# A change to a kernel

A Trainium2 kernel in raw Bass. Each change is traced through the code before it is run; then its result is given, and at the end why.

## The inputs

From the reference program:

~~~python
kernel_name = 'mk_early_fusion_d1_tok_img256_r4_0eaefa'
~~~

The reference program's inputs, by name, type and shape:

~~~text
x: float32 [16, 3, 224, 224]
txt: float32 [16, 32, 64]
L0_tok_W_embed: float32 [192, 64]
L0_tok_b_embed: float32 [64]
L0_tok_W_gcn: float32 [3, 64, 64]
L0_tok_b_gcn: float32 [3, 64]
L0_tok_W_out: float32 [64, 64]
L0_tok_b_out: float32 [64]
L0_tok_edge_index: int32 [2, 3024]
L0_attn_Wqkv: float32 [64, 192]
L0_attn_Wout: float32 [64, 64]
L0_attn_bout: float32 [64]
L0_attn_gamma: float32 [64]
L0_attn_beta: float32 [64]
L0_ffn_gate_w: float32 [64, 16]
L0_ffn_gate_b: float32 [16]
L0_ffn_w1: float32 [16, 64, 128]
L0_ffn_b1: float32 [16, 128]
L0_ffn_w2: float32 [16, 128, 64]
L0_ffn_b2: float32 [16, 64]
L0_ffn_gamma: float32 [64]
L0_ffn_beta: float32 [64]
~~~

## The kernel

This version passes the check below. Parts that the changes do not touch are left out, as marked.

~~~python
from contextlib import ExitStack
import math
import numpy as np
import concourse.bass as bass
from concourse import mybir
from concourse.alu_op_type import AluOpType as ALU
ACT = mybir.ActivationFunctionType
AX = mybir.AxisListType
F32 = mybir.dt.float32
F16 = mybir.dt.float16
BF16 = mybir.dt.bfloat16
I32 = mybir.dt.int32
GRID, PATCH, CH = 28, 8, 3
NODES = GRID * GRID
D = 64
TXT = 32
SEQ = NODES + TXT
IMAGES = 16
PAIRS = IMAGES // 2
HEADS, DH = 8, 8
TB = 112
NB = NODES // TB
TOK = SEQ // HEADS
NC = SEQ // TOK
LASTIMG = NODES - (NC - 1) * TOK
HALF = NODES // 2
RUN = PATCH // 2
KE = 2 * 2 * CH * PATCH
LAYERS = 3
EXPERTS, FF = 16, 128
GROUP = 4 * TOK
TMPS = 3
STEPS = 4 * EXPERTS
UNITS = STEPS // 2
PER = UNITS // 4
RING = 4
QUARTERS = UNITS // 2
TURNS = tuple(t for u in range(UNITS)
              for t in ((("unit", u), ("fold", (u // PER - 1) % 4)) if u % PER == 1 else (("unit", u),)))
REACH = GRID
EPS = 1e-5
SCALE = float(D) ** -0.5
TINY = 2.0 ** -60
HUGE = 3.0e38
def window(t):
    return max(0, TB * t - REACH), min(NODES, TB * (t + 1) + REACH)
GRAPH = (
    ("pixels", "act", 0, 0), ("pixels", "act", 1, 1), ("embed", "pe", 0, 1), ("embed", "pe", 1, 5), ("node_copy", "dve", 0, 8), ("aggregate", "pe", 0, 14),
    ("graph_relu", "act", 0, 22), ("node_mix", "pe", 1, 24), ("node_copy", "dve", 1, 25),
    ("aggregate", "pe", 1, 30), ("graph_relu", "act", 1, 35), ("node_mix", "pe", 2, 37),
    ("node_copy", "dve", 2, 43), ("aggregate", "pe", 2, 49), ("graph_relu", "act", 2, 54),
    ("tokens", "pe", 0, 58), ("tokens_copy", "dve", 0, 58),
)
ATTENTION = (
    ("ln_sum", "dve", 0, 0), ("ln_sub", "dve", 0, 0), ("ln_square", "act", 0, 2), ("ln_var", "dve", 0, 2),
    ("ln_rstd", "pool", 0, 2), ("ln_apply", "dve", 0, 5), ("x1_turn", "pe", 0, 7), ("x1_copy", "act", 0, 9),
    ("keys", "pe", 0, 10), ("keys_max", "dve", 0, 10), ("keys_exp", "act", 0, 14), ("keys_turn", "pe", 0, 14),
    ("keys_copy", "dve", 0, 14), ("kx", "pe", 0, 15), ("kx_copy", "dve", 0, 15), ("kq", "pe", 0, 16),
    ("kq_mask", "dve", 0, 16), ("vkq", "pe", 0, 17), ("vkq_copy", "dve", 0, 18), ("heads", "pe", 0, 19),
    ("heads_copy", "dve", 0, 19), ("heads_copy", "act", 1, 20), ("heads_turn", "pe", 0, 20),
# ... lines 61 to 67 left out
    ("top2_d", "dve", 0, 58), ("gates_turn", "pe", 0, 59), ("gates_copy", "act", 0, 60),
    ("hbeta", "pool", 0, 0), ("f_beta", "pool", 0, 46),
)
FINAL_0 = (
    ("fold", "pe", 0, 19), ("f_add", "dve", 0, 20), ("fold", "pe", 1, 35), ("f_add", "dve", 1, 36),
    ("fold", "pe", 2, 51), ("f_add", "dve", 2, 52),
    ("f_sum", "dve", 0, 36), ("f_sub", "dve", 0, 39), ("f_square", "act", 0, 43), ("f_var", "dve", 0, 45),
    ("f_rstd", "pool", 0, 45), ("f_gamma", "dve", 0, 48), ("f_apply", "dve", 0, 53),
    ("f_residual", "dve", 0, 60),
)
FINAL_1 = (
    ("fold", "pe", 3, 3), ("f_add", "dve", 3, 4), ("f_sum", "dve", 1, 5), ("f_sub", "dve", 1, 11), ("f_square", "act", 1, 15), ("f_var", "dve", 1, 16),
    ("f_rstd", "pool", 1, 18), ("f_gamma", "dve", 1, 19), ("f_apply", "dve", 1, 22),
    ("f_residual", "dve", 1, 28),
)
WEIGHTS = (
    (("gate_parts", "dve", 0, 20), ("fold_matrix", "dve", 0, 30), ("centre", "dve", 0, 35)),
    (("w1_turn", "pe", 0, 0), ("w1_max", "dve", 0, 2), ("w1_scale", "dve", 0, 4), ("w2_scale", "dve", 0, 7),
# ... lines 86 to 88 left out
def build(nc, x, txt, W_embed, b_embed, W_gcn, b_gcn, W_out, b_out, edges, Wqkv, Wout, bout, ga, ba,
          gate_w, gate_b, w1, b1, w2, b2, gf, bf, c_ident, c_iota, c_mask, c_pos, gates_d, out):
    E = edges.shape[1]
    EP = 126
    EC = E // EP
    assert EP * EC == E
    with ExitStack() as ctx:
        def sb(name, shape, dt=F32):
            return ctx.enter_context(nc.sbuf_tensor(name, shape, dt))
        def sem(name):
            return ctx.enter_context(nc.semaphore(name))
        F = ctx.enter_context(nc.psum_tensor("front", [128, 4, 512], F32))
        T = ctx.enter_context(nc.psum_tensor("expert_ps", [128, 4, 512], F32))
        Z, O = T[:, 0:2], T[:, 2:4]
# ... lines 103 to 124 left out
        gf_b = sb("gf_b", [TOK, D])
# ... lines 126 to 140 left out
        fold2 = sb("fold2", [128, D])
# ... lines 142 to 146 left out
        def carve(area, shape, dt=F32):
            n = int(np.prod(shape[1:])) * (4 if dt == F32 else 2) // 4
            v = area[0][0:shape[0], area[1]:area[1] + n]
            area[1] += n
            if dt != F32:
                v = v.bitcast(dt)
            names = "abcde"[:len(shape) - 1]
            return v.rearrange(f"p ({' '.join(names)}) -> p {' '.join(names)}", **dict(zip(names, shape[1:])))
        def over(shape, dt=F32):
            n = int(np.prod(shape[1:])) * (4 if dt == F32 else 2) // 4
            for area in shared:
                if area[1] + n <= area[0].shape[1]:
                    return carve(area, shape, dt)
            alone.append(sb(f"alone_{len(alone)}", shape, dt))
            return alone[-1]
# ... lines 162 to 179 left out
        xt = sb("xt", [KE, GRID, GRID * PATCH])
        px = sb("px", [KE, RUN, NODES])
        w1s = over([128, 2, EXPERTS, FF], F16)
        X = over([TB, NB, 2 * D])
        H = over([128, NODES])
# ... lines 185 to 194 left out
        ET = over([128, NC, TOK])
# ... lines 196 to 210 left out
        hres = over([TOK, 2, NC, 2, D])
        x2T = over([128, 2, 2, SEQ], F16)
        gate = over([TOK, 4, 2, PER, 4])
        hid = over([FF, 4, GROUP])
        gb = over([2 * D, RING, 2, GROUP])
        tmp = over([2 * D, TMPS, GROUP])
        acc = over([2 * D, 2, GROUP])
        ys = over([TOK, NC, D])
        fxc = over([TOK, NC, D])
        fst = sb("fst", [TOK, 5, NC])
        fin = over([TOK, 2, NC, D])
        s_const = sem("const_loaded")
        s_wz = sem("weights_zeroed")
        s_wemb = sem("embedding_loaded")
        s_w = sem("weights_loaded")
# ... lines 226 to 256 left out
        s_cnt = sem("edge_counts")
        s_adj = sem("adjacency")
        s_half = sem("exponent_set")
        s_b2 = sem("expert_biases_turned")
        s_fold2 = sem("fold_matrix_set")
        counts = {
            "x_in": 192, "pixels": 2, "txt_in": 32, "embedded": 2, "mixed": 4, "nodes": 6,
            "aggregated": 6, "graph": 6, "tokens_ps": 2, "tokens": 3, "stat": 7, "centred": 2, "squared": 3,
            "variance": 3, "rstd": 3, "normed": 3, "x1_turned": 2, "x1T_ready": 2, "keys_ps": 1, "kmax": 1,
            "kexp": 1, "keys_turned": 2, "keys_ready": 2, "kx_ps": 1, "kx_ready": 1, "kq_ps": 1, "kq_ready": 2,
            "vkq_ps": 1, "vkq_ready": 1, "heads_ps": 2, "heads_a": 1, "heads_b": 1, "heads_turned": 2,
            "zT_ready": 2, "attn_ps": 2, "attn": 2, "gam": 1, "hbeta": 1, "hres": 1, "x2_parts": 2, "x2_turned": 2, "x2T_ready": 2,
            "logits_ps": 2, "top2": 16, "top2b": 1, "top2_exp": 1, "gates": 5, "gates_turned": 1, "gates_ready": 1, "gates_out": 16,
            "hidden_ps": STEPS, "hidden": STEPS, "spread_0": 128, "spread_1": 128, "spread_2": 128, "spread_3": 128,
            "outputs_ps": UNITS, "gated": UNITS, "added": UNITS - 4,
            "fold_ps": 4, "summed": 4, "f_stat": 6, "f_centred": 2, "f_squared": 2, "f_variance": 2, "f_rstd": 2,
            "f_normed": 2, "f_gamma": 2, "f_beta": 1, "final": 2, "stored": 32,
        }
        sems = {k: sem("s_" + k) for k in counts}
        def after(eng, name, p, k):
            v = p * counts[name] + k
            if isinstance(v, int) and v <= 0:
                return
            eng.wait_ge(sems[name], v)
        def bc(ap, n):
            return ap.unsqueeze(2).to_broadcast([ap.shape[0], ap.shape[1], n])
        def rows(ap, g):
            return ap.unsqueeze(1).to_broadcast([ap.shape[0], g, ap.shape[1]])
        def flat(ap):
            return ap.rearrange("p c b d -> p (c b) d")
        def bank16(i):
            return F[:, i, :].bitcast(F16)
        block = ctx.enter_context(nc.Block())
        @block.sync
        def _(sp):
            def row_bc(dst, src, n):
                return sp.dma_start(dst[0:TOK, :], src.partition_broadcast(TOK))
            sp.dma_start(eidx[:], edges.rearrange("a (p j) -> p a j", j=EC)).then_inc(s_edge, 16)
            for d, s in ((iota, c_iota), (ident, c_ident)):
                sp.dma_start(d[:], s).then_inc(s_const, 16)
            def load_image_part(p, part):
                sh, b, c = part // 6, part // 3 % 2, part % 3
                src = x[bass.ds(2 * p + b, 1)].rearrange("o c (i h) w -> (o c) h i w", h=PATCH)
                r = PATCH * (CH * (2 * sh + b) + c)
                sp.dma_start(xt[r:r + PATCH, :, 0:GRID * PATCH - RUN * sh], src[c, :, :, RUN * sh:]
                             ).then_inc(sems["x_in"], 16)
            sp.wait_ge(s_wz, 1)
            for b in range(2):
# ... lines 305 to 331 left out
            def load_text(p):
                after(sp, "hbeta", p, 0)
                after(sp, "centred", p, 1 - 2)
                for b in range(2):
                    sp.dma_start(hL[LASTIMG:TOK, NC - 1, b, :], txt[bass.ds(2 * p + b, 1)].rearrange("o t d -> (o t) d")
                                 ).then_inc(sems["txt_in"], 16)
            def store(p, b):
                after(sp, "final", p, b + 1)
                sp.dma_start(out[bass.ds(2 * p + b, 1)].rearrange("o (c t) d -> (o t) c d", t=TOK), fin[:, b]
                             ).then_inc(sems["stored"], 16)
            def spread(p, par, k):
                if k < RING:
                    after(sp, "gated", p - 1, UNITS - 2 * RING + 2 * k + 2)
                else:
                    after(sp, "gated", p, 2 * (k - RING) + 2)
                g, u = k // 4, 2 * (k % 4)
                for e in range(2):
                    r = 64 * (g % 2) + 32 * e + 4 * u
                    src = gates_d[par, g // 2, r:r + 8].rearrange("r t -> (r t)")
                    sp.dma_start(gb[D * e:D * (e + 1), k % RING].rearrange("p u t -> p (u t)"),
                                 src.partition_broadcast(D)).then_inc(sems[f"spread_{k % RING}"], 16)
            def body(ahead, front, par, ffn, fpar, tail, last=False):
                if ahead is not None:
                    load_text(ahead)
                    if not last:
                        after(sp, "pixels", ahead, 2)
                for k in range(RING, QUARTERS):
                    if ffn is not None:
                        spread(ffn, fpar, k)
                    if ahead is not None and not last:
                        load_image_part(ahead + 1, k - RING)
                    if tail and k == 11:
                        store(ffn - 1, 1)
                if ffn is not None:
                    store(ffn, 0)
                if front is not None:
                    after(sp, "gates_ready", front, 1)
                    sp.dma_start(gates_d[par].rearrange("b r t -> r b t"), gT[:]).then_inc(sems["gates_out"], 16)
                    after(sp, "gates_out", front, 16)
                    for k in range(RING):
                        spread(front, par, k)
            body(0, None, None, None, None, False)
            body(1, 0, 0, None, None, False)
            body(2, 1, 1, 0, 0, False)
            body(3, 2, 0, 1, 1, True)
            with sp.Fori(0, (PAIRS - 4) // 2 - 1) as i:
                body(2 * i + 4, 2 * i + 3, 1, 2 * i + 2, 0, True)
                body(2 * i + 5, 2 * i + 4, 0, 2 * i + 3, 1, True)
            body(PAIRS - 2, PAIRS - 3, 1, PAIRS - 4, 0, True)
            body(PAIRS - 1, PAIRS - 2, 0, PAIRS - 3, 1, True, last=True)
            body(None, PAIRS - 1, 1, PAIRS - 2, 0, True)
            body(None, None, None, PAIRS - 1, 1, True)
            store(PAIRS - 1, 1)
            sp.wait_ge(sems["stored"], 32 * PAIRS)
        def run(eng, name, front_step, ffn_step, final_step, setup_step=None):
            def put(steps, step, n, p, par):
                for what, where, idx, slot in steps:
                    if where == name and slot == n:
                        step(what, idx, p, par)
            def body(ahead, front, par, ffn, fpar, tail, setup=None):
                for n in range(STEPS):
                    if ffn is not None:
                        ffn_step(ffn, fpar, n)
                    if tail:
                        put(FINAL_1, final_step, n, ffn - 1, 1 - fpar)
                    if ffn is not None:
                        put(FINAL_0, final_step, n, ffn, fpar)
                    if front is not None:
                        put(ATTENTION, front_step, n, front, par)
                    if ahead is not None:
                        put(GRAPH[4:] if setup == 0 else GRAPH, front_step, n, ahead, par)
                    if setup is not None:
                        put(WEIGHTS[setup], setup_step, n, 0, 0)
            body(0, None, None, None, None, False, setup=0)
            body(1, 0, 0, None, None, False, setup=1)
            body(2, 1, 1, 0, 0, False)
            body(3, 2, 0, 1, 1, True)
            with eng.Fori(0, (PAIRS - 4) // 2) as i:
                body(2 * i + 4, 2 * i + 3, 1, 2 * i + 2, 0, True)
                body(2 * i + 5, 2 * i + 4, 0, 2 * i + 3, 1, True)
            body(None, PAIRS - 1, 1, PAIRS - 2, 0, True)
            body(None, None, None, PAIRS - 1, 1, True)
            for n in range(STEPS):
                put(FINAL_1, final_step, n, PAIRS - 1, 1)
        NW = 2 * 7 + 8
        @block.tensor
        def _(pe):
            mm, tr = pe.matmul, pe.transpose
            def embed(p, idx):
                after(pe, "pixels", p, idx + 1)
                if idx == 0:
                    after(pe, "tokens", p, 0)
                for t in range(4 * idx, min(4 * idx + 4, NB)):
                    for w in range(RUN):
                        m = mm(F[0:TB, idx, 128 * (t % 4):128 * (t % 4 + 1)], px[:, w, TB * t:TB * (t + 1)],
                               wemb[:, w, :], start=(w == 0), stop=(w == RUN - 1))
                m.then_inc(sems["embedded"], 1)
            pe.wait_ge(s_oned, 2)
            for j in range(EC):
# ... lines 431 to 461 left out
            def count(q, t, n0, n1, inc):
                if q >= 4:
                    pe.wait_ge(s_adj, inc * (q - 3))
                bank = (Z if q % 4 < 2 else O)[0:TB, q % 2, :]
                s0, s1 = max(n0, TB * t), min(n1, TB * (t + 1))
                for j in range(EC):
                    m = mm(bank[:, 0:n1 - n0], hot[:, 0, j, TB * t:TB * (t + 1)], hot[:, 1, j, n0:n1],
                           start=(j == 0), stop=(j == EC - 1), skip_group_check=True)
                    if j == 0 and s0 < s1:
                        mm(bank[:, s0 - n0:s1 - n0], identb[:], identb[:, s0 - TB * t:s1 - TB * t],
                           start=False, stop=False, skip_group_check=True)
                m.then_inc(s_cnt, inc)
# ... lines 474 to 486 left out
            def setup_step(what, idx, p, par):
                if what == "w1_turn":
                    pe.wait_ge(s_adj, 2 * NB)
                    for e in range(EXPERTS):
                        t = tr(Z[:, e // 8, D * (e % 8):D * (e % 8 + 1)], w1n[:, e, :], ident[0:D, 0:D])
                    t.then_inc(s_w1t, 1)
                elif what == "w1_back":
                    pe.wait_ge(s_w1c, 6)
                    for e in range(EXPERTS):
                        dst = (O if idx == 0 else Z)[:, e // 8, :].bitcast(F16)
                        t = tr(dst[:, FF * (e % 8):FF * (e % 8 + 1)], w1T[:, idx, e].rearrange("f u k -> f (u k)"),
                               ident16[:])
                    t.then_inc(s_w1p, 1)
            def front_step(what, idx, p, par):
                if what == "embed":
                    embed(p, idx)
                elif what == "node_mix":
                    after(pe, "graph", p, 2 * idx)
                    for t in range(NB):
                        m = mm(F[0:TB, t // 4, 128 * (t % 4):128 * (t % 4 + 1)], H[:, TB * t:TB * (t + 1)],
                               wg[:, idx, :], start=True, stop=True)
                        if t in (3, 6):
                            m.then_inc(sems["mixed"], 1)
                elif what == "aggregate":
                    after(pe, "nodes", p, 2 * idx + 2)
# ... lines 512 to 610 left out
            def hidden(p, par, n):
                g, e = divmod(n, EXPERTS)
                if n == 0:
                    after(pe, "x2T_ready", p, 2)
                    if isinstance(p, int) and p == 0:
                        pe.wait_ge(s_w1s, 2)
                after(pe, "hidden", p, n - 1)
                for part in range(2):
                    m = mm(Z[:, n % 2, 0:GROUP], w1s[:, part, e, :],
                           x2T[:, par, g // 2, GROUP * (g % 2):GROUP * (g % 2 + 1)],
                           start=(part == 0), stop=(part == 1))
                m.then_inc(sems["hidden_ps"], 1)
            def bank_free(p, turn):
                kind, k = TURNS[(turn - 2) % len(TURNS)]
                q = p if turn >= 2 else p - 1
                if kind == "unit":
                    after(pe, "gated", q, k + 1)
                else:
                    after(pe, "summed", q - 1 if k == 3 else q, k + 1)
# ... lines 630 to 645 left out
                               hid[:, (n - 1 + e) % 4, TOK * c:TOK * (c + 1)], start=True, stop=True)
                m.then_inc(sems["outputs_ps"], 1)
            def final_step(what, g, p, par):
                if what == "fold":
                    turn = TURNS.index(("fold", g))
                    if isinstance(p, int) and p == 0 and g == 0:
                        pe.wait_ge(s_fold2, 1)
                    after(pe, "added", p, 7 * (g + 1))
                    if not (isinstance(p, int) and p == PAIRS - 1 and g == 3):
                        bank_free(p if g < 3 else p + 1, turn)
                    for c in range(4):
                        m = mm(O[0:TOK, turn % 2, D * c:D * (c + 1)], acc[:, g % 2, TOK * c:TOK * (c + 1)], fold2[:],
                               start=True, stop=True)
                    m.then_inc(sems["fold_ps"], 1)
            run(pe, "pe", front_step, ffn_step, final_step, setup_step)
        @block.scalar
        def _(act):
            act.wait_ge(s_wemb, 16 * 9)
            act.activation(pos, pos, ACT.Identity, bias=bemb[:]).then_inc(s_posb, 1)
            act.wait_ge(s_fold_ps, 1)
            act.copy(wembT.rearrange("p w k -> p (w k)"), F[:, 0, 0:KE * RUN]).then_inc(s_fold, 1)
            act.wait_ge(s_fold_ps, 2)
            act.copy(wemb[:].rearrange("p w d -> p (w d)"), F[0:KE, 1, :]).then_inc(s_fold, 1)
            act.wait_ge(s_posx_ps, 1)
            for h, k in ((0, 4), (1, 3)):
                act.copy(posx[:, 4 * h:4 * h + k, :].rearrange("p t d -> p (t d)"), Z[0:TB, h, 0:128 * k]
                         ).then_inc(s_posx, 1)
            def pixels(p, idx):
                if idx == 0:
                    after(act, "x_in", p, 192)
                after(act, "embedded", p, idx - 1)
                n = slice(4 * TB * idx, min(4 * TB * (idx + 1), NODES))
                act.copy(px[:, :, n], xt[:].rearrange("p i (j w) -> p w (i j)", w=PATCH)[:, 0:RUN, n]
                         ).then_inc(sems["pixels"], 1)
            pixels(0, 0)
            pixels(0, 1)
            act.wait_ge(s_dinv_ps, 1)
            act.copy(dinv[:, 0:4 * TB], F[0:TB, 2, 0:4 * TB]).then_inc(s_dinv, 1)
            act.copy(dinv[:, 4 * TB:], F[0:TB, 3, 0:3 * TB]).then_inc(s_dinv, 1)
            act.wait_ge(s_wcopy, 2)
            def setup_step(what, idx, p, par):
                if what == "w1_out":
                    act.wait_ge(s_w1p, idx + 1)
                    act.copy(w1s[:, idx].rearrange("p (h e) f -> p h (e f)", h=2), (Z if idx else O)[:].bitcast(F16)
                             ).then_inc(s_w1s, 1)
            def front_step(what, idx, p, par):
                if what == "pixels":
                    pixels(p, idx)
# ... lines 694 to 698 left out
                elif what == "ln_square":
                    after(act, *(("centred", p, 1), ("attn", p, 2), ("centred", p, 2))[idx])
                    act.activation(sq[:], xc[:], ACT.Square).then_inc(sems["squared"], 1)
                elif what == "x1_copy":
                    for h in range(2):
# ... lines 704 to 721 left out
                elif what == "x2_copy":
                    for b in range(2):
                        after(act, "x2_turned", p, b + 1)
                        act.copy(x2T[:, par, b, :], bank16(2 + b)[:, 0:SEQ]).then_inc(sems["x2T_ready"], 1)
                elif what == "gates_copy":
                    after(act, "gates_turned", p, 1)
                    after(act, "gates_out", p, 0)
                    act.copy(gT[:].rearrange("p b t -> p (b t)"), F[:, 2, 0:2 * TOK]).then_inc(sems["gates_ready"], 1)
                elif what == "top2_exp":
                    after(act, "top2", p, 10)
                    act.activation(tv[:, 5], tv[:, 4], ACT.Exp).then_inc(sems["top2_exp"], 1)
            def ffn_step(p, par, n):
                if isinstance(p, int) and p == 0 and n == 0:
                    act.wait_ge(s_wcopy, 4)
                after(act, "hidden_ps", p, n + 1)
                after(act, "outputs_ps", p, n // 2 - 1)
                act.activation(hid[:, n % 4, :], Z[:, n % 2, 0:GROUP], ACT.Relu,
                               bias=b1s[:, n % EXPERTS:n % EXPERTS + 1]).then_inc(sems["hidden"], 1)
            def final_step(what, b, p, par):
                if what == "f_square":
                    after(act, "f_centred", p, b + 1)
                    after(act, "stored", p, 0)
                    act.activation(fin[:, b], fxc[:], ACT.Square).then_inc(sems["f_squared"], 1)
            run(act, "act", front_step, ffn_step, final_step, setup_step)
        @block.vector
        def _(dve):
            tt, ts, cp = dve.tensor_tensor, dve.tensor_scalar, dve.tensor_copy
            dve.wait_ge(s_edge, 16)
            cp(ef[:], eidx[:]).then_inc(s_ef, 1)
# ... lines 751 to 755 left out
            def one_hots(a, j0, j1):
                for j in range(j0, j1):
                    m = ts(hot[:, a, j, :], iota16[0:EP, :], ef[:, a, j:j + 1], None, ALU.is_equal)
                    if a == 1:
                        m.then_inc(s_dst, 1)
                return m
# ... lines 762 to 768 left out
            for h, k in ((0, 4), (1, 3)):
                tt(ddiag[:, 4 * h:4 * h + k, :], O[0:TB, h, 0:TB * k].rearrange("p (t m) -> p t m", m=TB),
                   rows(ident[0:TB, 0:TB], k), ALU.mult).then_inc(s_diag, 1)
            dve.wait_ge(s_diag, 2)
            dve.tensor_reduce(degc[:], ddiag, AX.X, ALU.add).then_inc(s_diag, 1)
            dve.wait_ge(s_diag, 3)
            ts(degc[:], degc[:], 1.0, None, ALU.add).then_inc(s_deg, 1)
            one_hots(0, 3, 12)
            dve.wait_ge(s_reachT, 1)
            dve.tensor_reduce(far_max[:], F[0:1, 2, 0:EP], AX.X, ALU.max).then_inc(s_reach, 1)
            dve.wait_ge(s_reach, 3)
            ts(far[:], far_max[:], float(REACH), None, ALU.is_gt).then_inc(s_far, 1)
            dve.wait_ge(s_dsrc, 1)
            tt(ddiag, rows(ident[0:TB, 0:TB], NB), bc(dsrc[:], TB), ALU.mult).then_inc(s_ddiag, 1)
            one_hots(0, 12, EC).then_inc(s_hot, 1)
            dve.wait_ge(s_far, 1)
            far_dve = dve.value_load(far[0:1, 0:1], min_val=0, max_val=1)
            dve.wait_ge(s_dinv, 2)
            def weigh(q, t, n0, n1, inc):
                dve.wait_ge(s_cnt, inc * (q + 1))
                dve.scalar_tensor_tensor(adj[:, t, n0:n1], (Z if q % 4 < 2 else O)[0:TB, q % 2, 0:n1 - n0],
                                         dsrc[:, t:t + 1], dinv[:, n0:n1], ALU.mult, ALU.mult).then_inc(s_adj, inc)
            with dve.If(far_dve):
                for q in range(2 * NB):
# ... lines 793 to 798 left out
            cp(wvT[:], F[:, 3, 192:320]).then_inc(s_wcopy, 1)
            cp(b1s[:], F[:, 3, 320:336]).then_inc(s_wcopy, 1)
            cp(b2p[:], F[:, 3, 336:336 + PER]).then_inc(s_b2, 1)
            def setup_step(what, idx, p, par):
                if what == "fold_matrix":
                    tt(fold2[:], ident[:, 0:D], ident[:, D:], ALU.add).then_inc(s_fold2, 1)
                elif what == "w1_max":
                    dve.wait_ge(s_w1t, 1)
                    for h in range(2):
                        dve.tensor_reduce(w1max[:, 8 * h:8 * h + 8], Z[:, h, :].rearrange("p (e k) -> p e k", k=D),
                                          AX.X, ALU.max, apply_absolute_value=True).then_inc(s_w1c, 1)
                    dve.wait_ge(s_w1c, 2)
                    ts(w1max[:], w1max[:], TINY, None, ALU.max).then_inc(s_w1c, 1)
                    dve.wait_ge(s_w1c, 3)
                    ts(w1pow[:].bitcast(I32), w1max[:].bitcast(I32), 0x7F800000, None, ALU.bitwise_and
                       ).then_inc(s_w1c, 1)
                    dve.wait_ge(s_w1c, 4)
                    dve.reciprocal(w1inv[:], w1pow[:]).then_inc(s_inv, 1)
                elif what == "w1_scale":
                    dve.wait_ge(s_inv, 1)
                    dve.wait_ge(s_wcopy, 3)
                    tt(b1s[:], b1s[:], w1inv[:], ALU.mult).then_inc(s_wcopy, 1)
                    for h in range(2):
                        m = tt(w1sc[:, 8 * h:8 * h + 8, :], Z[:, h, :].rearrange("p (e k) -> p e k", k=D),
                               bc(w1inv[:, 8 * h:8 * h + 8], D), ALU.mult)
                    m.then_inc(s_w1c, 1)
                elif what == "w2_scale":
                    tt(w2s[:], w2s[:], bc(w1pow[:], D), ALU.mult)
                elif what == "w1_hi":
                    dve.wait_ge(s_w1c, 5)
                    for u in range(2):
                        m = cp(w1T[:, 0, :, u, :], w1sc[:])
                    m.then_inc(s_w1hi, 1)
                elif what == "w1_lo":
                    dve.wait_ge(s_w1hi, 1)
                    m = tt(w1T[:, 1, :, idx, :], w1sc[:], w1T[:, 0, :, idx, :], ALU.subtract)
                    if idx == 1:
                        m.then_inc(s_w1c, 1)
                elif what == "gate_parts":
                    cp(gw3[:, 0, :], gw[:]).then_inc(s_gw, 1)
                    dve.wait_ge(s_gw, 1)
                    tt(gwr[:, 0, :], gw[:], gw3[:, 0, :], ALU.subtract).then_inc(s_gw, 1)
                    dve.wait_ge(s_gw, 2)
                    cp(gw3[:, 1, :], gwr[:, 0, :]).then_inc(s_gw, 1)
                    dve.wait_ge(s_gw, 3)
                    tt(gwr[:, 1, :], gwr[:, 0, :], gw3[:, 1, :], ALU.subtract).then_inc(s_gw, 1)
                    dve.wait_ge(s_gw, 4)
                    cp(gw3[:, 2, :], gwr[:, 1, :]).then_inc(s_gw, 1)
                elif what == "centre":
                    dve.tensor_reduce(wmean[:, 0:2], watt[:].rearrange("p (b d) -> p b d", b=2), AX.X, ALU.add
                                      ).then_inc(s_cen, 1)
                    dve.tensor_reduce(wmean[0:TOK, 2:3], batt[:], AX.X, ALU.add).then_inc(s_cen, 1)
                    dve.wait_ge(s_cen, 2)
                    ts(wmean[:, 0:2], wmean[:, 0:2], -1.0 / D, None, ALU.mult).then_inc(s_cen, 1)
                    ts(wmean[0:TOK, 2:3], wmean[0:TOK, 2:3], -1.0 / D, None, ALU.mult).then_inc(s_cen, 1)
                    dve.wait_ge(s_cen, 4)
                    tt(watt[:].rearrange("p (b d) -> p b d", b=2), watt[:].rearrange("p (b d) -> p b d", b=2),
                       bc(wmean[:, 0:2], D), ALU.add).then_inc(s_cen, 1)
                    ts(batt[:], batt[:], wmean[0:TOK, 2:3], None, ALU.add).then_inc(s_cen, 1)
            STAT0 = (0, 1, 4)
            def ln_sum(src, stats, groups, pre):
                dve.tensor_reduce(stats[:, 0, 0:groups], src, AX.X, ALU.add).then_inc(sems[pre + "stat"], 1)
            def ln_sub(src, dst_c, stats, groups, p, n0, pre):
                after(dve, pre + "stat", p, n0 + 1)
                ts(stats[:, 1, 0:groups], stats[:, 0, 0:groups], -1.0 / D, None, ALU.mult
                   ).then_inc(sems[pre + "stat"], 1)
                after(dve, pre + "stat", p, n0 + 2)
                tt(dst_c, src, bc(stats[:, 1, 0:groups], D), ALU.add).then_inc(sems[pre + "centred"], 1)
            def ln_var(sqv, stats, groups, p, k, n0, pre):
                after(dve, pre + "squared", p, k + 1)
                dve.tensor_reduce(stats[:, 2, 0:groups], sqv, AX.X, ALU.add).then_inc(sems[pre + "stat"], 1)
                after(dve, pre + "stat", p, n0 + 3)
                ts(stats[:, 3, 0:groups], stats[:, 2, 0:groups], 1.0 / D, EPS, ALU.mult, ALU.add
                   ).then_inc(sems[pre + "variance"], 1)
            def front_step(what, idx, p, par):
                if what == "node_copy":
                    for h, (t0, t1) in enumerate(((0, 4), (4, 7))):
                        ps = F[0:TB, h, 0:128 * (t1 - t0)]
                        dst = X[:, t0:t1, :].rearrange("p t f -> p (t f)")
                        if idx == 0:
# ... lines 879 to 882 left out
                            tt(dst, ps, posx[:, t0:t1, :].rearrange("p t f -> p (t f)"), ALU.add
                               ).then_inc(sems["nodes"], 1)
                        else:
                            after(dve, "mixed", p, 2 * idx + h - 1)
                            after(dve, "aggregated", p, 2 * idx)
                            cp(dst, ps).then_inc(sems["nodes"], 1)
                elif what == "tokens_copy":
                    after(dve, "tokens_ps", p, 2)
# ... lines 891 to 950 left out
                elif what == "res_gamma":
                    after(dve, "attn", p, 2)
                    tt(flat(yn[:]), xc[:], rows(ga_b[:], 2 * NC), ALU.mult).then_inc(sems["gam"], 1)
                elif what == "res_beta":
                    after(dve, "normed", p, 2)
                    after(dve, "hbeta", p, 1)
                    after(dve, "final", p - 2, 2)
                    tt(flat(hres[:, par]), flat(yn[:]), flat(hb[:]), ALU.add).then_inc(sems["hres"], 1)
                elif what == "x2_hi":
                    after(dve, "normed", p, 3)
# ... lines 961 to 965 left out
                elif what == "top2_sum":
                    for b in range(2):
                        after(dve, "logits_ps", p, b + 1)
                        dve.tensor_reduce(lg[:, NC * b:NC * (b + 1), :],
                                          F[0:TOK, 2 + b, 0:48 * NC].rearrange("p (c u e) -> p c e u", u=3, e=EXPERTS),
                                          AX.X, ALU.add).then_inc(sems["top2"], 1)
                    after(dve, "top2", p, 2)
                    tt(lg[:], lg[:], rows(gateb[:], 2 * NC), ALU.add).then_inc(sems["top2"], 1)
                elif what == "top2_a":
                    after(dve, "top2", p, 3)
# ... lines 976 to 983 left out
                elif what == "top2_c":
                    tt(hit[:, 1], lg2[:], bc(tv[:, 1], EXPERTS), ALU.is_equal).then_inc(sems["top2"], 1)
                    after(dve, "top2", p, 11)
                    tt(hit[:, 1], hit[:, 1], rows(rev[:], 2 * NC), ALU.mult).then_inc(sems["top2"], 1)
                    after(dve, "top2", p, 12)
                    dve.tensor_reduce(tv[:, 3], hit[:, 1], AX.X, ALU.max).then_inc(sems["top2"], 1)
                    after(dve, "top2", p, 13)
                    tt(ohot[:, 1], hit[:, 1], bc(tv[:, 3], EXPERTS), ALU.is_equal).then_inc(sems["top2"], 1)
                elif what == "top2_d":
                    after(dve, "top2_exp", p, 1)
                    ts(tv[:, 6], tv[:, 5], 1.0, None, ALU.add).then_inc(sems["top2"], 1)
                    after(dve, "top2", p, 15)
                    dve.reciprocal(tv[:, 7], tv[:, 6]).then_inc(sems["top2"], 1)
                    after(dve, "top2", p, 16)
                    tt(tv[:, 8], tv[:, 5], tv[:, 7], ALU.mult).then_inc(sems["gates"], 1)
                    tt(hit[:, 0], ohot[:, 0], bc(tv[:, 7], EXPERTS), ALU.mult).then_inc(sems["gates"], 1)
                    after(dve, "gates", p, 2)
                    tt(hit[:, 1], ohot[:, 1], bc(tv[:, 8], EXPERTS), ALU.mult).then_inc(sems["gates"], 1)
                    after(dve, "gates", p, 3)
                    parts = hit[:].rearrange("p k (g c) (u e) -> p k g c u e", c=4, e=2)
                    for e in range(2):
                        tt(gate[:, :, e].rearrange("p g u c -> p g c u"), parts[:, 0, :, :, :, e], parts[:, 1, :, :, :, e],
                           ALU.add).then_inc(sems["gates"], 1)
            def top(src, k, p, n0):
                dve.tensor_reduce(tv[:, k], src[:], AX.X, ALU.max).then_inc(sems["top2"], 1)
                after(dve, "top2", p, n0 + 1)
                tt(hit[:, k], src[:], bc(tv[:, k], EXPERTS), ALU.is_equal).then_inc(sems["top2"], 1)
                after(dve, "top2", p, n0 + 2)
                tt(hit[:, k], hit[:, k], rows(rev[:], 2 * NC), ALU.mult).then_inc(sems["top2"], 1)
                after(dve, "top2", p, n0 + 3)
                dve.tensor_reduce(tv[:, 2 + k], hit[:, k], AX.X, ALU.max).then_inc(sems["top2b"], 1)
                after(dve, "top2b", p, 1)
                tt(ohot[:, k], hit[:, k], bc(tv[:, 2 + k], EXPERTS), ALU.is_equal).then_inc(sems["top2"], 1)
                after(dve, "top2", p, n0 + 4)
            def ffn_step(p, par, n):
                if n % 2 == 1:
# ... lines 1020 to 1033 left out
                    dve.scalar_tensor_tensor(dst, O[:, turn % 2, 0:GROUP], b2p[:, ep:ep + 1], gb[:, k % RING, u % 2, :],
                                             ALU.add, ALU.mult).then_inc(sems["gated"], 1)
            def final_step(what, b, p, par):
                if what == "f_add":
                    g, turn = b, TURNS.index(("fold", b))
                    after(dve, "fold_ps", p, g + 1)
                    if g % 2 == 0:
                        after(dve, "f_centred", p, g // 2)
                    h = slice(4 * (g % 2), 4 * (g % 2) + 4)
                    tt(ys[:, h, :], O[0:TOK, turn % 2, 0:4 * D].rearrange("p (c d) -> p c d", d=D),
                       x2[:, par, h, g // 2, :], ALU.add).then_inc(sems["summed"], 1)
                elif what == "f_sum":
                    after(dve, "summed", p, 2 * b + 2)
                    ln_sum(ys[:], fst, NC, "f_")
                elif what == "f_sub":
                    after(dve, "final", p, b)
                    ln_sub(ys[:], fxc[:], fst, NC, p, 3 * b, "f_")
                elif what == "f_var":
                    ln_var(fin[:, b], fst, NC, p, b, 3 * b, "f_")
                elif what == "f_gamma":
                    after(dve, "f_squared", p, b + 1)
                    tt(fxc[:], fxc[:], rows(gf_b[:], NC), ALU.mult).then_inc(sems["f_gamma"], 1)
                elif what == "f_apply":
                    after(dve, "f_gamma", p, b + 1)
                    after(dve, "f_rstd", p, b + 1)
                    tt(fxc[:], fxc[:], bc(fst[:, 4, 0:NC], D), ALU.mult).then_inc(sems["f_normed"], 1)
                elif what == "f_residual":
                    after(dve, "f_normed", p, b + 1)
                    after(dve, "f_beta", p, 1)
                    tt(fin[:, b], fxc[:], hres[:, par, :, b, :], ALU.add).then_inc(sems["final"], 1)
            run(dve, "dve", front_step, ffn_step, final_step, setup_step)
        @block.gpsimd
        def _(pool):
            tt = pool.tensor_tensor
            pool.memset(ones16[:], 1.0).then_inc(s_oned, 1)
            for w in (wemb, wg, wtok, wk, wq, wv, watt):
                m = pool.memset(w[:], 0.0)
            m.then_inc(s_wz, 1)
            pool.memset(ones[:], 1.0).then_inc(s_oned, 1)
            pool.memset(mhalf[:], -0.5).then_inc(s_half, 1)
            for e in range(EXPERTS):
                m = pool.memset(rev[:, e:e + 1], float(EXPERTS - e))
            m.then_inc(s_half, 1)
            pool.wait_ge(s_half, 2)
            pool.wait_ge(s_deg, 1)
            tt(dsrc[:], degc[:], mhalf[0:TB, 0:NB], ALU.pow).then_inc(s_dsrc, 1)
            pool.wait_ge(s_w, 16 * NW)
            def front_step(what, idx, p, par):
                if what == "ln_rstd":
                    after(pool, "variance", p, idx + 1)
                    tt(st[:, idx, 4], st[:, idx, 3], mhalf[0:TOK, 0:2 * NC], ALU.pow).then_inc(sems["rstd"], 1)
                elif what == "f_beta":
                    after(pool, "centred", p, 2)
                    tt(flat(hres[:, par]), flat(hres[:, par]), rows(bf_b[:], 2 * NC), ALU.add
                       ).then_inc(sems["f_beta"], 1)
                elif what == "hbeta":
                    if idx == 0:
                        after(pool, "tokens", p, 3)
                        after(pool, "hres", p, 0)
                        tt(flat(hb[:]), flat(hL[:]), rows(ba_b[:], 2 * NC), ALU.add).then_inc(sems["hbeta"], 1)
            def ffn_step(p, par, n):
                if n % 2 == 1:
                    u = n // 2
                    g, ep = divmod(u, PER)
                    if ep:
                        after(pool, "gated", p, u + 1)
                        after(pool, "added", p, 7 * g + ep - 1)
                        tt(acc[:, g % 2], acc[:, g % 2], tmp[:, (7 * g + ep) % TMPS], ALU.add
                           ).then_inc(sems["added"], 1)
            def final_step(what, b, p, par):
                if what == "f_rstd":
                    after(pool, "f_variance", p, b + 1)
                    tt(fst[:, 4, 0:NC], fst[:, 3, 0:NC], mhalf[0:TOK, 0:NC], ALU.pow).then_inc(sems["f_rstd"], 1)
            run(pool, "pool", front_step, ffn_step, final_step)
def constants():
# ... lines 1109 to 1120 left out
_INS = ["x", "txt", "L0_tok_W_embed", "L0_tok_b_embed", "L0_tok_W_gcn", "L0_tok_b_gcn", "L0_tok_W_out",
# ... lines 1122 to 1124 left out
def kernel(**inputs):
# ... lines 1126 to 1129 left out
    for name in _INS:
        a = np.ascontiguousarray(inputs[name])
        arrays["in_" + name] = a
        args.append(nc.dram_tensor("in_" + name, a.shape, mybir.dt.from_np(a.dtype), kind="ExternalInput").ap())
    for name, a in constants().items():
        arrays["const_" + name] = a
        args.append(nc.dram_tensor("const_" + name, a.shape, mybir.dt.from_np(a.dtype), kind="ExternalInput").ap())
    out = nc.dram_tensor("out_0", (IMAGES, SEQ, D), F32, kind="ExternalOutput").ap()
    gates_d = nc.dram_tensor("gates_d", (2, 2, 128, TOK), F32, kind="Internal").ap()
# ... lines 1139 to 1142 left out
~~~

## The check

Each version is built for the chip and then run in the instruction-level simulator with its race detector on. The run must end, and the outputs must be finite and agree with the reference within bounds. A version can fail by a data race, a semaphore race, a deadlock, NaN or inf, wrong values, a read of memory that it has not written, or a refusal by the build. The simulator fills memory that was never written with NaN and refuses most reads of bytes that still belong to an earlier tile. The race detector takes semaphore waits and drains, with what follows from them, as order. Queue order serves between TensorE's matmuls and transposes, except in the row-tile case below; on another engine it does not order a compute instruction's write after an earlier compute instruction's read, whatever the distance. It also counts as data races, when nothing orders them, two engines on one PSUM bank and 32-partition quadrant, reads included; two matmuls from different row tiles of one tiling mode into one bank and quadrant; and two Pool instructions in which different Q7 cores both read or both write the same 16 partitions, the cores being counted from each operand's start partition. A wait on an engine's compute instruction covers its earlier compute instructions. Most reads of SBUF or PSUM bytes last written under another tensor's name are refused, padding included.

## Change 1, to the kernel above

~~~diff
--- before.py
+++ after.py
@@ -45,12 +45,13 @@
 def window(t):
     return max(0, TB * t - REACH), min(NODES, TB * (t + 1) + REACH)
 GRAPH = (
-    ("pixels", "act", 0, 0), ("pixels", "act", 1, 1), ("embed", "pe", 0, 1), ("embed", "pe", 1, 5), ("node_copy", "dve", 0, 8), ("aggregate", "pe", 0, 14),
+    ("embed", "pe", 0, 0), ("embed", "pe", 1, 3), ("node_copy", "dve", 0, 8), ("aggregate", "pe", 0, 14),
     ("graph_relu", "act", 0, 22), ("node_mix", "pe", 1, 24), ("node_copy", "dve", 1, 25),
     ("aggregate", "pe", 1, 30), ("graph_relu", "act", 1, 35), ("node_mix", "pe", 2, 37),
     ("node_copy", "dve", 2, 43), ("aggregate", "pe", 2, 49), ("graph_relu", "act", 2, 54),
     ("tokens", "pe", 0, 58), ("tokens_copy", "dve", 0, 58),
 )
+PIXELS = tuple(("pixels", "act", k, 20 + 4 * k) for k in range(2 * RUN))
 ATTENTION = (
     ("ln_sum", "dve", 0, 0), ("ln_sub", "dve", 0, 0), ("ln_square", "act", 0, 2), ("ln_var", "dve", 0, 2),
     ("ln_rstd", "pool", 0, 2), ("ln_apply", "dve", 0, 5), ("x1_turn", "pe", 0, 7), ("x1_copy", "act", 0, 9),
@@ -71,12 +72,12 @@
 FINAL_0 = (
     ("fold", "pe", 0, 19), ("f_add", "dve", 0, 20), ("fold", "pe", 1, 35), ("f_add", "dve", 1, 36),
     ("fold", "pe", 2, 51), ("f_add", "dve", 2, 52),
-    ("f_sum", "dve", 0, 36), ("f_sub", "dve", 0, 39), ("f_square", "act", 0, 43), ("f_var", "dve", 0, 45),
+    ("f_square", "act", 0, 43), ("f_var", "dve", 0, 45),
     ("f_rstd", "pool", 0, 45), ("f_gamma", "dve", 0, 48), ("f_apply", "dve", 0, 53),
     ("f_residual", "dve", 0, 60),
 )
 FINAL_1 = (
-    ("fold", "pe", 3, 3), ("f_add", "dve", 3, 4), ("f_sum", "dve", 1, 5), ("f_sub", "dve", 1, 11), ("f_square", "act", 1, 15), ("f_var", "dve", 1, 16),
+    ("fold", "pe", 3, 3), ("f_add", "dve", 3, 4), ("f_square", "act", 1, 15), ("f_var", "dve", 1, 16),
     ("f_rstd", "pool", 1, 18), ("f_gamma", "dve", 1, 19), ("f_apply", "dve", 1, 22),
     ("f_residual", "dve", 1, 28),
 )
@@ -215,7 +216,6 @@
         gb = over([2 * D, RING, 2, GROUP])
         tmp = over([2 * D, TMPS, GROUP])
         acc = over([2 * D, 2, GROUP])
-        ys = over([TOK, NC, D])
         fxc = over([TOK, NC, D])
         fst = sb("fst", [TOK, 5, NC])
         fin = over([TOK, 2, NC, D])
@@ -260,7 +260,7 @@
         s_b2 = sem("expert_biases_turned")
         s_fold2 = sem("fold_matrix_set")
         counts = {
-            "x_in": 192, "pixels": 2, "txt_in": 32, "embedded": 2, "mixed": 4, "nodes": 6,
+            "x_in": 192, "pixels": 2 * RUN, "txt_in": 32, "embedded": 2, "mixed": 4, "nodes": 6,
             "aggregated": 6, "graph": 6, "tokens_ps": 2, "tokens": 3, "stat": 7, "centred": 2, "squared": 3,
             "variance": 3, "rstd": 3, "normed": 3, "x1_turned": 2, "x1T_ready": 2, "keys_ps": 1, "kmax": 1,
             "kexp": 1, "keys_turned": 2, "keys_ready": 2, "kx_ps": 1, "kx_ready": 1, "kq_ps": 1, "kq_ready": 2,
@@ -269,7 +269,7 @@
             "logits_ps": 2, "top2": 16, "top2b": 1, "top2_exp": 1, "gates": 5, "gates_turned": 1, "gates_ready": 1, "gates_out": 16,
             "hidden_ps": STEPS, "hidden": STEPS, "spread_0": 128, "spread_1": 128, "spread_2": 128, "spread_3": 128,
             "outputs_ps": UNITS, "gated": UNITS, "added": UNITS - 4,
-            "fold_ps": 4, "summed": 4, "f_stat": 6, "f_centred": 2, "f_squared": 2, "f_variance": 2, "f_rstd": 2,
+            "fold_ps": 4, "summed": 4, "f_stat": 2, "f_squared": 2, "f_variance": 2, "f_rstd": 2,
             "f_normed": 2, "f_gamma": 2, "f_beta": 1, "final": 2, "stored": 32,
         }
         sems = {k: sem("s_" + k) for k in counts}
@@ -354,7 +354,7 @@
                 if ahead is not None:
                     load_text(ahead)
                     if not last:
-                        after(sp, "pixels", ahead, 2)
+                        after(sp, "pixels", ahead, 2 * RUN)
                 for k in range(RING, QUARTERS):
                     if ffn is not None:
                         spread(ffn, fpar, k)
@@ -372,15 +372,9 @@
                         spread(front, par, k)
             body(0, None, None, None, None, False)
             body(1, 0, 0, None, None, False)
-            body(2, 1, 1, 0, 0, False)
-            body(3, 2, 0, 1, 1, True)
-            with sp.Fori(0, (PAIRS - 4) // 2 - 1) as i:
-                body(2 * i + 4, 2 * i + 3, 1, 2 * i + 2, 0, True)
-                body(2 * i + 5, 2 * i + 4, 0, 2 * i + 3, 1, True)
-            body(PAIRS - 2, PAIRS - 3, 1, PAIRS - 4, 0, True)
-            body(PAIRS - 1, PAIRS - 2, 0, PAIRS - 3, 1, True, last=True)
-            body(None, PAIRS - 1, 1, PAIRS - 2, 0, True)
-            body(None, None, None, PAIRS - 1, 1, True)
+            for p in range(2, PAIRS + 2):
+                body(p if p < PAIRS else None, p - 1 if p <= PAIRS else None, (p - 1) % 2, p - 2, p % 2, p > 2,
+                     last=p == PAIRS - 1)
             store(PAIRS - 1, 1)
             sp.wait_ge(sems["stored"], 32 * PAIRS)
         def run(eng, name, front_step, ffn_step, final_step, setup_step=None):
@@ -399,18 +393,15 @@
                     if front is not None:
                         put(ATTENTION, front_step, n, front, par)
                     if ahead is not None:
-                        put(GRAPH[4:] if setup == 0 else GRAPH, front_step, n, ahead, par)
+                        put(GRAPH[2:] if setup == 0 else GRAPH, front_step, n, ahead, par)
+                        if ahead + 1 < PAIRS:
+                            put(PIXELS, front_step, n, ahead + 1, par)
                     if setup is not None:
                         put(WEIGHTS[setup], setup_step, n, 0, 0)
             body(0, None, None, None, None, False, setup=0)
             body(1, 0, 0, None, None, False, setup=1)
-            body(2, 1, 1, 0, 0, False)
-            body(3, 2, 0, 1, 1, True)
-            with eng.Fori(0, (PAIRS - 4) // 2) as i:
-                body(2 * i + 4, 2 * i + 3, 1, 2 * i + 2, 0, True)
-                body(2 * i + 5, 2 * i + 4, 0, 2 * i + 3, 1, True)
-            body(None, PAIRS - 1, 1, PAIRS - 2, 0, True)
-            body(None, None, None, PAIRS - 1, 1, True)
+            for p in range(2, PAIRS + 2):
+                body(p if p < PAIRS else None, p - 1 if p <= PAIRS else None, (p - 1) % 2, p - 2, p % 2, p > 2)
             for n in range(STEPS):
                 put(FINAL_1, final_step, n, PAIRS - 1, 1)
         NW = 2 * 7 + 8
@@ -418,7 +409,7 @@
         def _(pe):
             mm, tr = pe.matmul, pe.transpose
             def embed(p, idx):
-                after(pe, "pixels", p, idx + 1)
+                after(pe, "pixels", p, RUN * (idx + 1))
                 if idx == 0:
                     after(pe, "tokens", p, 0)
                 for t in range(4 * idx, min(4 * idx + 4, NB)):
@@ -649,7 +640,7 @@
                 if what == "fold":
                     turn = TURNS.index(("fold", g))
                     if isinstance(p, int) and p == 0 and g == 0:
-                        pe.wait_ge(s_fold2, 1)
+                        pe.wait_ge(s_fold2, 2)
                     after(pe, "added", p, 7 * (g + 1))
                     if not (isinstance(p, int) and p == PAIRS - 1 and g == 3):
                         bank_free(p if g < 3 else p + 1, turn)
@@ -670,15 +661,17 @@
             for h, k in ((0, 4), (1, 3)):
                 act.copy(posx[:, 4 * h:4 * h + k, :].rearrange("p t d -> p (t d)"), Z[0:TB, h, 0:128 * k]
                          ).then_inc(s_posx, 1)
-            def pixels(p, idx):
-                if idx == 0:
+            def pixels(p, k):
+                idx, w = divmod(k, RUN)
+                if k == 0:
                     after(act, "x_in", p, 192)
-                after(act, "embedded", p, idx - 1)
+                if w == 0:
+                    after(act, "embedded", p, idx - 1)
                 n = slice(4 * TB * idx, min(4 * TB * (idx + 1), NODES))
-                act.copy(px[:, :, n], xt[:].rearrange("p i (j w) -> p w (i j)", w=PATCH)[:, 0:RUN, n]
+                act.copy(px[:, w, n], xt[:].rearrange("p i (j w) -> p w (i j)", w=PATCH)[:, w, n]
                          ).then_inc(sems["pixels"], 1)
-            pixels(0, 0)
-            pixels(0, 1)
+            for k in range(2 * RUN):
+                pixels(0, k)
             act.wait_ge(s_dinv_ps, 1)
             act.copy(dinv[:, 0:4 * TB], F[0:TB, 2, 0:4 * TB]).then_inc(s_dinv, 1)
             act.copy(dinv[:, 4 * TB:], F[0:TB, 3, 0:3 * TB]).then_inc(s_dinv, 1)
@@ -739,7 +732,7 @@
                                bias=b1s[:, n % EXPERTS:n % EXPERTS + 1]).then_inc(sems["hidden"], 1)
             def final_step(what, b, p, par):
                 if what == "f_square":
-                    after(act, "f_centred", p, b + 1)
+                    after(act, "summed", p, 2 * b + 2)
                     after(act, "stored", p, 0)
                     act.activation(fin[:, b], fxc[:], ACT.Square).then_inc(sems["f_squared"], 1)
             run(act, "act", front_step, ffn_step, final_step, setup_step)
@@ -802,6 +795,8 @@
             def setup_step(what, idx, p, par):
                 if what == "fold_matrix":
                     tt(fold2[:], ident[:, 0:D], ident[:, D:], ALU.add).then_inc(s_fold2, 1)
+                    dve.wait_ge(s_fold2, 1)
+                    ts(fold2[:], fold2[:], -1.0 / D, None, ALU.add).then_inc(s_fold2, 1)
                 elif what == "w1_max":
                     dve.wait_ge(s_w1t, 1)
                     for h in range(2):
@@ -1038,18 +1033,12 @@
                     g, turn = b, TURNS.index(("fold", b))
                     after(dve, "fold_ps", p, g + 1)
                     if g % 2 == 0:
-                        after(dve, "f_centred", p, g // 2)
+                        after(dve, "final", p, g // 2)
                     h = slice(4 * (g % 2), 4 * (g % 2) + 4)
-                    tt(ys[:, h, :], O[0:TOK, turn % 2, 0:4 * D].rearrange("p (c d) -> p c d", d=D),
+                    tt(fxc[:, h, :], O[0:TOK, turn % 2, 0:4 * D].rearrange("p (c d) -> p c d", d=D),
                        x2[:, par, h, g // 2, :], ALU.add).then_inc(sems["summed"], 1)
-                elif what == "f_sum":
-                    after(dve, "summed", p, 2 * b + 2)
-                    ln_sum(ys[:], fst, NC, "f_")
-                elif what == "f_sub":
-                    after(dve, "final", p, b)
-                    ln_sub(ys[:], fxc[:], fst, NC, p, 3 * b, "f_")
                 elif what == "f_var":
-                    ln_var(fin[:, b], fst, NC, p, b, 3 * b, "f_")
+                    ln_var(fin[:, b], fst, NC, p, b, b - 2, "f_")
                 elif what == "f_gamma":
                     after(dve, "f_squared", p, b + 1)
                     tt(fxc[:], fxc[:], rows(gf_b[:], NC), ALU.mult).then_inc(sems["f_gamma"], 1)
~~~

### Trace

1. The diff, hunk by hunk.
   - GRAPH: the two `pixels` entries go; `embed` moves from slots 1 and 5 to 0 and 3. New `PIXELS`: eight ACT entries at slots 20, 24, ..., 48. Touches `xt`, `px`, F banks 0 and 1, `x_in`, `pixels`, `embedded`.
   - FINAL_0 and FINAL_1: `f_sum` and `f_sub` are dropped. `f_add` stays at slots 20, 36, 52 and 4; `f_residual` stays at 60 and 28.
   - SBUF: `ys` is removed; `fxc` takes its role.
   - Counts: `pixels` 2 to 8, `f_stat` 6 to 2, `f_centred` removed.
   - SP: the `pixels` wait becomes 8 per pair; `Fori` becomes a Python loop.
   - `run`: same unrolling; `GRAPH[2:]` for setup 0; PIXELS is put for pair `ahead + 1`.
   - `embed` waits for `RUN * (idx + 1)`; `fold` waits `s_fold2` for 2.
   - `pixels(p, k)` copies one `w` at a time.
   - `f_square` waits on `summed`; `fold_matrix` subtracts 1/D; `f_add` writes `fxc` and waits on `final`; `ln_var` gets `n0 = b - 2`.

2. Unrolled loop arguments. p=2 gives `body(2, 1, 1, 0, 0, False)`; p=3 gives `body(3, 2, 0, 1, 1, True)`; p=8 gives `body(None, 7, 1, 6, 0, True)`; p=9 gives `body(None, None, 0, 7, 1, True)`, whose `par` is unused because `front` is None. `last` is true at p=7 only. These match the old calls. `GRAPH[2:]` for setup 0 drops the two embeds, as `GRAPH[4:]` dropped two pixels and two embeds. Closed.

3. Does the centred fold matrix still give the right mean? `fold2[k, d]` becomes `[k % 64 == d] - 1/64`, so the product subtracts the feature mean from the expert sum. The mean of `x2` must be zero too. Its producing lines are left out, but the only affine parameters passed are `ga, ba, gf, bf`, used in the attention residual and the final norm, so a plain normalised `x2` is consistent. On DVE the second `ts` waits `s_fold2` for 1 after the `tt`, raises it to 2, and PE waits for 2. Ordered; nothing printed contradicts the algebra.

4. `ln_var` arithmetic: it waits `f_stat` for 2p + (b - 2) + 3 = 2p + b + 1, directly after its own reduce raised it to that value. For b=0, p=0 that is 1; for b=1, 2. Counts agree. `fst[:, 0]` and `fst[:, 1]` have no printed reader left in the final norm.

5. `pixels` reuse of `px`. For pair 3, k=0 waits `embedded` for 2·3 - 1 = 5, which is `embed(2, 0)`; k=4 waits for 6, which is `embed(2, 1)`. Later `w` copies follow on ACT after those waits. PE `embed(p, 0)` waits `pixels` for 8p + 4, and idx 1 for 8p + 8. The halves 0:448 and 448:784 match the embed tiles. SP reloads `xt` only after 8·ahead + 8. WAR and RAW close.

6. When does `x_in` for the pair ahead become complete? SP's `body(ahead)` runs, for `k in range(RING, QUARTERS)`, that is k = 4..15, first `spread(ffn, fpar, k)` and then `load_image_part(ahead + 1, k - RING)`. That is twelve parts of 16, 192 in all; the last part is issued after `spread` with k=15. `spread` there does `after(sp, "gated", p, 2 * (k - RING) + 2)`, which at k=15 asks for gated 24 of pair `ffn`.

7. The ACT side, in `body(2, 1, 1, 0, 0, False)`. `put(PIXELS, front_step, n, ahead + 1, par)` at n=20 calls `pixels(3, 0)`, which does `after(act, "x_in", p, 192)` with p=3: 192·3 + 192 = 768. That includes all twelve parts of pair 3, which SP issues in this same body. In `body(0)` and `body(1)` `ffn` is None, so there were no spreads and pairs 1 and 2 loaded freely.

8. Can gated reach 24 while ACT stands at slot 20? A unit's output matmul reads `hid`, written by the ACT relu in `ffn_step`, one per step n. `ffn_step` precedes PIXELS in the slot, so ACT has issued relus n=0..20 only. PE's `hidden` also waits `hidden` for n - 1. Unit u reads `hid[:, (n - 1 + e) % 4]`, so two steps feed each unit; 21 relus feed at most 10 full units, and gated stays at 10 or below. Spread k=8 asks for gated 10; k=9 asks for 12. SP stops no later than k=9, with parts for k = 9..15 unissued. `x_in` stays below 768, and ACT waits on SP while SP waits on gated, which waits on ACT. Nothing printed breaks the cycle. Formerly `pixels` for pair 3 sat at slot 0 of the next body, after SP could finish.

9. Could an earlier load of pair 3 satisfy it? The prologue (partly left out) loads before `body(0)`, and each body adds one pair. The single `xt` and the wait for `pixels` 8·2 + 8 = 24 before loading pair 3 fit that reading.

10. `f_add` for g=2. It sits at DVE slot 52 and does `after(dve, "final", p, g // 2)`: for p=0 that is `final` ≥ 1. The only increment of `final` is `f_residual`, DVE slot 60 for b=0, later on the same queue. The former wait was on `f_centred`, raised by `f_sub` at slot 39, and wrote the separate `ys`. DVE would therefore wait for its own later instruction in `body(2)` at n=52. This is a second, independent hang, certain from printed lines alone. g=0 waits 2p, met by the previous pair's `f_residual` at slot 28 of the tail; but for p ≥ 1, `f_add` 0 at slot 20 of FINAL_0 precedes that tail `f_residual` at slot 28 of the same body, since `ffn - 1` is the tail pair. That is the same fault again.

11. Earlier embed slots 0 and 3 against the other uses of F banks 0 and 1: some of those lines are left out, so no finding there. `xt` viewed as `p w (i j)` has strides 224 = 28·8, so the merge is legal, and ACT may read and write SBUF.

12. Ranking: the ACT/SP cycle at slot 20 of `body(2)` comes first, with DVE's self-wait at slot 52 behind it; both are certain on every schedule, with no printed race ahead of them. A hang is the forecast.

Verdict before the run: it deadlocks (chance of passing: 2 in 100).

### Result

The version deadlocked.

~~~text
DeadlockException: Deadlock detected!
simulate(): machine quiescent with 9 timeline(s) still parked — deadlock:
  Core 0: PE waits for ACT, ACT waits for SP, SP waits for DVE, DVE waits for PE.
  The program has branches, so an instruction said to be still to come may never run.
  Core 0: PE is stuck at I-2025 (Matmult, kernel.py:610): s_hidden (Sem191) is 21 and must be >= 22. ACT I-7722 (Activation, kernel.py:731) would add 1, but comes 3 instructions after I-7718, where ACT is stuck; 490 more instructions would add to it.
  Core 0: ACT is stuck at I-7718 (EventSemaphore, just before kernel.py:671): s_x_in (Sem140) is 656 and must be >= 768. SP I-174 (DMACopy, kernel.py:301) would add 16, but comes 2 instructions after I-172, where SP is stuck; 54 more instructions would add to it.
  Core 0: SP is stuck at I-172 (DMACopy, kernel.py:351): s_gated (Sem197) is 10 and must be >= 12. DVE I-9944 (TensorScalarPtr, kernel.py:1029) would add 1, but comes 1 instruction after I-9943, where DVE is stuck; 245 more instructions would add to it.
  Core 0: DVE is stuck at I-9943 (EventSemaphore, just before kernel.py:1029): s_outputs_ps (Sem196) is 10 and must be >= 11. PE I-2036 (Matmult, kernel.py:636) would add 1, but comes 10 instructions after I-2025, where PE is stuck; 245 more instructions would add to it.
  Core 0: PL is stuck at I-12100 (EventSemaphore, just before kernel.py:1090): s_gated (Sem197) is 10 and must be >= 11. DVE I-9944 (TensorScalarPtr, kernel.py:1029) would add 1, but comes 1 instruction 
~~~

## Trying a fix

Steps 6 to 8 found this cycle: ACT's s_x_in 656 against 768 is three pairs plus five parts; SP's s_gated 10 against 12 is the spread for k=9. Step 10's DVE self-wait on `final` remains hidden behind it and needs a buffer per `b`.

~~~diff
--- before.py
+++ after.py
@@ -217,5 +217,5 @@
         tmp = over([2 * D, TMPS, GROUP])
         acc = over([2 * D, 2, GROUP])
-        fxc = over([TOK, NC, D])
+        fxc = [over([TOK, NC, D]) for b in range(2)]
         fst = sb("fst", [TOK, 5, NC])
         fin = over([TOK, 2, NC, D])
@@ -356,9 +356,9 @@
                     if not last:
                         after(sp, "pixels", ahead, 2 * RUN)
+                        for part in range(QUARTERS - RING):
+                            load_image_part(ahead + 1, part)
                 for k in range(RING, QUARTERS):
                     if ffn is not None:
                         spread(ffn, fpar, k)
-                    if ahead is not None and not last:
-                        load_image_part(ahead + 1, k - RING)
                     if tail and k == 11:
                         store(ffn - 1, 1)
@@ -735,5 +735,5 @@
                     after(act, "summed", p, 2 * b + 2)
                     after(act, "stored", p, 0)
-                    act.activation(fin[:, b], fxc[:], ACT.Square).then_inc(sems["f_squared"], 1)
+                    act.activation(fin[:, b], fxc[b][:], ACT.Square).then_inc(sems["f_squared"], 1)
             run(act, "act", front_step, ffn_step, final_step, setup_step)
         @block.vector
@@ -1034,7 +1034,7 @@
                     after(dve, "fold_ps", p, g + 1)
                     if g % 2 == 0:
-                        after(dve, "final", p, g // 2)
+                        after(dve, "final", p, g // 2 - 1)
                     h = slice(4 * (g % 2), 4 * (g % 2) + 4)
-                    tt(fxc[:, h, :], O[0:TOK, turn % 2, 0:4 * D].rearrange("p (c d) -> p c d", d=D),
+                    tt(fxc[g // 2][:, h, :], O[0:TOK, turn % 2, 0:4 * D].rearrange("p (c d) -> p c d", d=D),
                        x2[:, par, h, g // 2, :], ALU.add).then_inc(sems["summed"], 1)
                 elif what == "f_var":
@@ -1042,13 +1042,13 @@
                 elif what == "f_gamma":
                     after(dve, "f_squared", p, b + 1)
-                    tt(fxc[:], fxc[:], rows(gf_b[:], NC), ALU.mult).then_inc(sems["f_gamma"], 1)
+                    tt(fxc[b][:], fxc[b][:], rows(gf_b[:], NC), ALU.mult).then_inc(sems["f_gamma"], 1)
                 elif what == "f_apply":
                     after(dve, "f_gamma", p, b + 1)
                     after(dve, "f_rstd", p, b + 1)
-                    tt(fxc[:], fxc[:], bc(fst[:, 4, 0:NC], D), ALU.mult).then_inc(sems["f_normed"], 1)
+                    tt(fxc[b][:], fxc[b][:], bc(fst[:, 4, 0:NC], D), ALU.mult).then_inc(sems["f_normed"], 1)
                 elif what == "f_residual":
                     after(dve, "f_normed", p, b + 1)
                     after(dve, "f_beta", p, 1)
-                    tt(fin[:, b], fxc[:], hres[:, par, :, b, :], ALU.add).then_inc(sems["final"], 1)
+                    tt(fin[:, b], fxc[b][:], hres[:, par, :, b, :], ALU.add).then_inc(sems["final"], 1)
             run(dve, "dve", front_step, ffn_step, final_step, setup_step)
         @block.gpsimd
~~~

The image loads no longer stand behind any `gated` wait; `pixels` still guards `xt`. Each `fxc[b]` is rewritten only after `final` reaches 2p + b - 1, the residual of the previous pair that read it, already queued earlier. Two buffers take the space of the former `ys` and `fxc`. What remains is the risk in left-out lines, such as the zero mean of `x2` or the banks at the earlier embed slots. Chance of passing: 85 in 100.

The patched version passed the check.

The pass confirms that the patched version ends with correct values; it was not run on a chip. It cures both cycles, though no run tested either hunk alone. The forecast's "no longer stand behind any `gated` wait" holds only within one body: the spreads of the body before still precede the loads in SP's queue. Given up are the space saved by dropping `ys` and the interleaving of image loads with spreads.

## Why change 1 failed

The rule, from the code and the message: a wait must not depend on work behind it in its own queue, directly or through other queues. The passing kernel had the same SP loop, but `pixels` for pair 3 sat at slots 0 and 1 of the next body, behind every relu that the loads needed. A chip would hang too: the Trainium skill's page on debugging hangs lists unsatisfiable semaphore waits as a cause.

The trace in hindsight. The verdict was right. Steps 6 to 8 decided it.

Step 7 errs in one detail: for `body(1)` it says that there were no spreads, but SP calls `spread(front, par, k)` there for four k, after its image loads, so pair 2 still loads freely.

Step 10's second hang follows from the printed lines but was not reached in the failing run. The patched version lacks it: `f_add` for g=0 needs `final` 2p − 1, raised in the body before, and g=2 needs 2p, raised by the tail at slot 28.

Step 3 (`x2` mean) and step 9 (prologue loads) rested on left-out lines. The correct values of the patched version bear out the first, and the reported count fits the second. Step 11 left the earlier embed slots open; the patched version keeps slots 0 and 3, and the check found no race there.

To carry over. When a consumer of prefetched data moves to an earlier slot of a software pipeline, find the last load it needs, the progress count that the loading queue waits for before issuing it, and whether that count can be reached, directly or through other queues, while the consumer's own engine stands at the new slot.
